# A change to a kernel

A Trainium2 kernel in raw Bass. Each change is traced through the code before it is run; then its result is given, and at the end why.

## The inputs

From the reference program:

~~~python
kernel_name = 'mk_recurrent_d2_jaxref_r8_34a7ce'
~~~

The reference program's inputs, by name, type and shape:

~~~text
L0_attn_x: float32 [4, 1024, 128]
L0_attn_k1: float32 [16, 128]
L0_attn_k2: float32 [16, 128]
L0_attn_k3: float32 [16, 128]
L0_attn_a1: float32 [16, 64, 1]
L0_attn_a2: float32 [16, 64, 1]
L0_attn_b1: float32 [16, 64, 1]
L0_attn_b2: float32 [16, 64, 1]
L0_attn_c: float32 [16, 64, 1]
L0_attn_value_weight: float32 [16, 128, 64]
L0_attn_output_weight: float32 [16, 128, 64]
L0_ffn_norm_w: float32 [128]
L0_ffn_w_macro: float32 [4, 128]
L0_ffn_w_micro: float32 [4, 2, 128]
L0_ffn_w1: float32 [8, 256, 128]
L0_ffn_w2: float32 [8, 128, 256]
L1_attn_rby: float32 [3]
L1_attn_Wq: float32 [128, 128]
L1_attn_bq: float32 [128]
L1_attn_Wk: float32 [128, 128]
L1_attn_bk: float32 [128]
L1_attn_Wv: float32 [128, 128]
L1_attn_bv: float32 [128]
L1_attn_Wo: float32 [128, 128]
L1_attn_bo: float32 [128]
L1_attn_ln_gamma: float32 [128]
L1_attn_ln_beta: float32 [128]
L1_ffn_wqkv: float32 [2, 128, 1536]
L1_ffn_q_scale: float32 [2, 64]
L1_ffn_k_scale: float32 [2, 64]
L1_ffn_wo: float32 [2, 512, 128]
L1_ffn_ln_g: float32 [2, 128]
L1_ffn_ln_b: float32 [2, 128]
L1_ffn_w1: float32 [2, 128, 682]
L1_ffn_b1: float32 [2, 682]
L1_ffn_w2: float32 [2, 341, 128]
L1_ffn_b2: float32 [2, 128]
~~~

## The kernel

This version passes the check below. Parts that the changes do not touch are left out, as marked.

~~~python
from contextlib import ExitStack
import numpy as np
import concourse.bass as bass
from concourse import mybir
from concourse.alu_op_type import AluOpType as ALU
ACT = mybir.ActivationFunctionType
F32 = mybir.dt.float32
BF16 = mybir.dt.bfloat16
I32 = mybir.dt.int32
AX = mybir.AxisListType.X
B, N, W = 4, 1024, 128
P = 128
T = N // P
HALF = 512
# ... lines 15 to 23 left out
GH, NGRP = 4, 4
PCS = 3
PARTS_W = 12
Q_STACK = ((0, 1, 2), (3, 4), (5,))
K_STACK = ((0, 3, 5), (1, 4), (2,))
# ... lines 29 to 38 stand in the diff
LAG = 4
EARLY = 1
DEPTH = 2
FU = 6
# ... lines 43 to 51 left out
def build(nc, d, out):
    with ExitStack() as ctx:
# ... lines 54 to 57 left out
        PS = ctx.enter_context(nc.psum_tensor("PS", [P, 8, HALF], F32))
# ... lines 59 to 63 left out
        ident, upper, ones = res["ident"], res["upper"], res["ones"]
# ... lines 65 to 85 left out
        xa, s1 = s_at, zz
# ... lines 87 to 96 left out
        def take(shape, dt=F32, at=None):
            n = int(np.prod(shape))
            words = n if dt == F32 else (n + 1) // 2
            if at is None:
                at = used[0]
                used[0] += words
            assert at + words <= 22272, (shape, at, words)
            v = arena[:, at:at + words]
            if dt == BF16:
                v = v.bitcast(BF16)
            names = " ".join(f"d{i}" for i in range(len(shape)))
            return v.rearrange(f"p ({names}) -> p {names}", **{f"d{i}": s for i, s in enumerate(shape)})
# ... lines 109 to 158 left out
        QS = take([NGRP, 2, N], BF16)
        KS = take([NGRP, 2, N], BF16)
        vaug = take([T, H1, 32])
        pb = take([8, N])
        qkf, qkr = [v[:].rearrange("p (q t) w -> p q (t w)", q=2) for v in (xf, tmp2)]
        qk3 = take([2, 3, N], BF16, route_end)
        on = tmp[:].rearrange("p t w -> p (t w)")
        den_t = tmp2[:].rearrange("p t w -> p (t w)")
        o_t = xT[:]
# ... lines 168 to 175 stand in the diff
        kT = take([4, WIN + N])
        qT = take([4, N])
        vl = take([T, INNER])
        vz = take([T, INNER])
# ... lines 180 to 192 left out
        after = used[0]
# ... lines 194 to 200 left out
        qk_b = flat[2:4]
        qk_sq = [[part[3], v[:].rearrange("p t w -> p (t w)")] for v in (xf, xn2)]
        used[0] = 4 * (WIN + N)
        gl = take([2, HALF])
        hg = take([3, N])
        names = """out_gone xnT_ps xnT lg clipped ex c3 c3T_ps c3T rs den_ps ab ab3 ab3T_ps ab3T v_ps vsb x_ps cv sm bx_ps bsb ax_ps t1 ub o s_ps s
        xr xrT_ps xrT rt rt_read rt_in rt_ex up_ps hs y ym z g0 xn2
        xa xaT_ps xaT q_ps k_ps v1_ps qkf bf1 r1 bf2 bf3 vaug scr_w0 scr_w1 qs_early qs_loaded0 qs_loaded1 qs_loaded2 qs_loaded3 mx_ps mx mtop mT_ps mrw msp m_scr m_row
        st_ps p pv on on_moved ot_ps tn ob_ps otn xab op_ps op_rd x2 s1
        sh_ps hsh0 hsh1 hcp_v hT_ps hT hT_late qkv_ps sq rotb rqe qkr kq_ps kq vl s_lps ml p_exp pn ssq ssq_ok rq0 rot vz ptd pt_ps pt o_lps olT ol_ps xf
        ffn_tile g_ps a_ps gl hg y2_ps xb gfin obuf
        cleared dve_step act_step arrive""".split()
        l0_names = names[1:names.index("xn2")]
        turn_names = ["out_gone", "cleared", "dve_step", "act_step", "arrive"]
        S = {n: sem(n) for n in names}
# ... lines 216 to 225 left out
        for k in range(2 * LOOPS):
            for e in range(E):
                if k in (1, 2) and e == 3:
                    up_ring.append(("xT", k + 1, 0))
                if k in (1, 2) and e == 4:
                    up_ring.append(("rt", k + 1, 0))
                for c in ((0, 1, 2, 3) if e == 0 else (2 * e + 2, 2 * e + 3) if e + 1 < E else ()):
                    up_ring.append(("up", k, c))
                if k == 3:
                    up_ring += [(v, 0, 0) for v in {5: ("xaT",), 6: ("q", "k"), 7: ("v",)}.get(e, ())]
        up_ring += [(v, 1, 0) for v in ("xaT", "q", "k", "v")]
# ... lines 237 to 264 stand in the diff
            return (1, 2 if l == 0 else 6)[i]
        def bc(v, shape, axis):
            return v.unsqueeze(axis).broadcast_to(shape)
        def meet(eng, b):
# ... lines 269 to 272 left out
        def _(sp):
# ... lines 274 to 279 left out
            for h in range(H1):
                sp.dma_start(d["scr_k"][h, STACK:STACK + PIECES_M], one_f[0:PIECES_M, 0]).then_inc(S0["one_w"], 16)
            sp.wait_ge(S0["one_w"], 16 * H1)
            scr_q, scr_k, scr_m = d["scr_q"], d["scr_k"], d["scr_m"]
            sp.dma_start(x_in[:], d["x"][0].rearrange("(t p) w -> p t w", p=P)).then_inc(x_loaded, 16)
            sp.sem_inc(S["out_gone"], 1)
            with sp.Fori(0, B) as b:
                x_next = d["x"][bass.ds(b + 1, 1)].rearrange("a (t p) w -> p (a t) w", p=P)
                ob_ = out[bass.ds(b, 1)].rearrange("a (t p) w -> p (a t) w", p=P)
                for hf in range(2):
                    cols = slice(HALF * hf, HALF * hf + HALF)
# ... lines 291 to 296 left out
                    if hf == 0:
                        sp.wait_ge(S["scr_w0"], 16 * PARTS_W)
                        sp.wait_ge(S["z"], 4 * E)
                        for r in range(2):
                            sp.dma_start(QS[64 * r:64 * r + STACK, 0, :, cols], stack_of(scr_q, 0, r)[:, :, cols])\
                                .then_inc(S["qs_early"], 16)
                            sp.dma_start(KS[64 * r:64 * r + STACK + PIECES_M, 0, :, cols],
                                         stack_of(scr_k, 0, r)[:, :, cols]).then_inc(S["qs_early"], 16)
                sp.wait_ge(S["scr_w1"], 16 * PARTS_W)
                def load_group(g):
                    for r in range(2):
# ... lines 308 to 328 stand in the diff
                            .then_inc(S["on_moved"], 16)
                sp.dma_start(QS[0:STACK, 0, :, HALF:N], stack_of(scr_q, 0, 0)[:, :, HALF:N]).then_inc(S["qs_loaded0"], 16)
                sp.dma_start(KS[0:STACK + PIECES_M, 0, :, HALF:N], stack_of(scr_k, 0, 0)[:, :, HALF:N])\
# ... lines 332 to 345 stand in the diff
                    for t in range(T):
                        sp.wait_ge(S["vl"], l * T + t + 1)
                        if l == 0 and t == 0:
                            sp.wait_ge(S["cleared"], 3)
# ... lines 350 to 378 left out
        def _(pool):
            with pool.Fori(0, B) as b:
# ... lines 381 to 392 left out
                pool.memset(vaug[:, :, :, DK:32], 1.0).then_inc(S["cleared"], 1)
                for k in range(2 * LOOPS):
                    half = slice(T // 2 * (k % 2), T // 2 * (k % 2) + T // 2)
                    for e in range(E - 1):
                        m = E * k + e
                        pool.wait_ge(S["ym"], m + 1)
                        if m:
                            pool.wait_ge(S["z"], m)
                        src = xn if k < 2 and e == 0 else zz
# ... lines 402 to 415 stand in the diff
                pool.wait_ge(S["cleared"], 2)
                pool.memset(vz[64:P, 0], 0.0).then_inc(S["cleared"], 1)
                pool.wait_ge(S["cleared"], 3)
# ... lines 419 to 444 left out
        def _(act):
# ... lines 446 to 461 left out
            with act.Fori(0, B) as b:
                link = stepper(act, S["act_step"])
                for i in range(2):
                    act.wait_ge(S["xnT_ps"], 4 * i + 4)
                    act.copy(xT[:, i * HALF:i * HALF + HALF], PS[:, 6 + i, :]).then_inc(S["xnT"], 1)
                act.wait_ge(S["clipped"], 1)
                act.activation(ex, cl, ACT.Exp).then_inc(S["ex"], 1)
                def move_v(c):
# ... lines 470 to 473 left out
                    act.copy(vsb[:, c % 2], pair(0)).then_inc(S["vsb"], 1)
# ... lines 475 to 479 left out
                act.copy(cross3T[0:PCS * H0], PS[0:PCS * H0, 2:4, :].rearrange("p a n -> p (a n)")).then_inc(S["c3T"], 1)
                move_v(0)
                act.wait_ge(S["ab3T_ps"], 1)
                act.copy(AB3T, pair(4)).then_inc(S["ab3T"], 1)
                act.wait_ge(S["bx_ps"], 1)
                act.copy(bsb[:, 0], pair(6)).then_inc(S["bsb"], 1)
                move_v(1)
                move_v(2)
                for c in range(1, CH):
# ... lines 489 to 491 left out
                    act.copy(bsb[:, c % 2], pair(4)).then_inc(S["bsb"], 1)
# ... lines 493 to 496 left out
                def rows_in(hf):
                    act.wait_ge(S["xaT_ps"], 4 * hf + 4)
                    act.copy(xT[:, HALF * hf:HALF * hf + HALF], PS[:, up_bank("xaT", hf, 0), :]).then_inc(S["xaT"], 1)
                def project(hf):
                    cols = slice(HALF * hf, HALF * hf + HALF)
                    act.wait_ge(S["q_ps"], hf + 1)
                    act.activation(qkf[:, 0], PS[:, up_bank("q", hf, 0), :], ACT.Identity, bias=bqc, scale=cq)\
                        .then_inc(S["qkf"], 1)
                    act.wait_ge(S["k_ps"], hf + 1)
                    act.activation(qkf[:, 1], PS[:, up_bank("k", hf, 0), :], ACT.Identity, bias=res["bk"][:, 0:1])\
                        .then_inc(S["qkf"], 1)
                    for qk in range(2):
                        act.wait_ge(S["qkf"], 2 * hf + qk + 1)
                        act.copy(qk3[:, qk, 0, cols], qkf[:, qk]).then_inc(S["bf1"], 1)
                def second_part(hf):
                    for qk in range(2):
                        act.wait_ge(S["r1"], 2 * hf + qk + 1)
                        act.copy(qk3[:, qk, 1, HALF * hf:HALF * hf + HALF], qkr[:, qk]).then_inc(S["bf2"], 1)
                for k in range(2 * LOOPS):
                    for e in range(E):
# ... lines 517 to 527 left out
                        if k == 0 and e == 0:
                            act.wait_ge(S["s_ps"], CH)
                            for i in range(2):
                                act.copy(s_at[:, 4 * i:4 * i + 4].rearrange("p t w -> p (t w)"), PS[:, 6 + i, :])\
                                    .then_inc(S["s"], 4)
                        if k in (1, 2) and e == 5:
                            half = slice(T // 2 * ((k + 1) % 2), T // 2 * ((k + 1) % 2) + T // 2)
# ... lines 535 to 549 left out
                for qk in range(2):
                    act.wait_ge(S["bf2"], 2 + qk + 1)
                    for slot in (K_STACK if qk else Q_STACK)[1]:
                        act.dma_start(d["scr_k" if qk else "scr_q"][:, DK * slot:DK * slot + DK, HALF:N],
                                      qk3[:, qk, 1, HALF:N]).then_inc(S["scr_w1"], 16)
                act.wait_ge(S["scr_w1"], 16 * PARTS_W)
                act.dma_start(QS[64:64 + STACK, 0, :, HALF:N], stack_of(d["scr_q"], 0, 1)[:, :, HALF:N])\
# ... lines 557 to 583 stand in the diff
                for l in range(DEPTH):
                    for i in range(2):
                        act.wait_ge(S["hT_ps"], 16 * l + 4 * i + 4)
                        act.copy(hT[0:64, i * HALF:i * HALF + HALF], PS[0:64, hT_bank(l, i), :]).then_inc(S["hT"], 1)
                    if l == 0:
                        act.wait_ge(S["cleared"], 3)
                    def keep(t):
                        u = l * T + t
                        act.wait_ge(S["kq_ps"], 2 * u + 1)
                        act.copy(qT[:, :, P * t:P * t + P], PS[:, 6, :].rearrange("p (c n) -> p c n", c=4)).then_inc(S["kq"], 1)
                        act.wait_ge(S["kq_ps"], 2 * u + 2)
                        act.copy(kT[:, :, WIN + P * t:WIN + P * t + P],
                                 PS[:, 7, :].rearrange("p (c n) -> p c n", c=4)).then_inc(S["kq"], 1)
                    for t in range(T + LAG + 1 - EARLY):
# ... lines 598 to 600 left out
                        if t < T:
# ... lines 602 to 605 left out
                            act.copy(vl[:, t], PS[:, 4 + t % 2, :]).then_inc(S["vl"], 1)
# ... lines 607 to 610 left out
                        if t == T:
                            act.activation(sc[0:1, 9:10], ident[0:1, 0:1], ACT.Exp)
                    for u in range(T + 4):
# ... lines 614 to 626 left out
                        if 2 <= u <= T + 1:
# ... lines 628 to 631 left out
                            act.copy(pt[:, m % 2, 0], PS[:, 4, :].rearrange("p (c n) -> p c n", c=4)).then_inc(S["pt"], 1)
                        if 3 <= u <= T + 2:
# ... lines 634 to 637 left out
                            act.copy(olT[:, q % 2], PS[:, 6, :].rearrange("p (c n) -> p c n", c=4))\
# ... lines 639 to 644 left out
                    act.activation(sc[0:1, 8:9], ident[0:1, 0:1], ACT.Gelu)
# ... lines 646 to 661 left out
        def _(dve):
# ... lines 663 to 673 left out
            link(dve.tensor_copy(identb[:], ident[:]))
# ... lines 675 to 678 left out
            for i in range(2):
                for c in range(CH):
# ... lines 681 to 685 left out
                    link(dve.tensor_scalar(u_k[:, n % 2], u_a[:, n % 2], MAGIC, MAGIC, ALU.add, ALU.subtract))
                    dve.tensor_tensor(u_a[:, n % 2], u_a[:, n % 2], u_k[:, n % 2], ALU.subtract)\
# ... lines 688 to 768 left out
            with dve.Fori(0, B) as b:
# ... lines 770 to 808 left out
                    link(dve.tensor_tensor(c2, c2, bc(res["before"][:], sq4, 1), ALU.mult))
# ... lines 810 to 840 left out
                dve.tensor_tensor(cross3[:, :, 2], rem, cross3[:, :, 1], ALU.subtract).then_inc(S["c3"], 1)
# ... lines 842 to 856 left out
                link(dve.tensor_tensor(rem2, AB, ab3[0], ALU.subtract))
                link(dve.tensor_copy(ab3[1], rem2))
                dve.tensor_tensor(ab3[2], rem2, ab3[1], ALU.subtract).then_inc(S["ab3"], 1)
                for c in range(CH):
# ... lines 861 to 867 left out
                    if c == CH - 1:
                        route_read(0, slice(0, T), PS[:, 1, 0:T * 12])
# ... lines 870 to 877 left out
                route_in(0, slice(0, T))
                route_out(0, slice(0, T))
                def last_z(k):
                    half = slice(T // 2 * (k % 2), T // 2 * (k % 2) + T // 2)
# ... lines 882 to 885 left out
                def gate(hf):
                    half = slice(T // 2 * hf, T // 2 * hf + T // 2)
# ... lines 888 to 893 left out
                def placed(hf):
                    half = slice(T // 2 * hf, T // 2 * hf + T // 2)
                    dve.wait_ge(S["xn2"], T // 2 * (hf + 1))
                    dve.tensor_tensor(xa[:, half], xn2[:, half], pe_tok[:, half], ALU.add).then_inc(S["xa"], 1)
                def values_in(hf):
                    dve.wait_ge(S["v1_ps"], hf + 1)
                    dve.wait_ge(S["cleared"], 1)
                    dve.tensor_tensor(vaug[:, 4 * hf:4 * hf + 4, :, 0:DK],
                                      PS[:, up_bank("v", hf, 0), :].rearrange("p (t h c) -> p t h c", t=4, c=DK),
                                      bc(res["bv"].rearrange("p (h c) -> p h c", c=DK), [P, 4, H1, DK], 1), ALU.add)\
                        .then_inc(S["vaug"], 1)
                def rest(hf):
                    for qk in range(2):
                        dve.wait_ge(S["bf1"], 2 * hf + qk + 1)
                        dve.tensor_tensor(qkr[:, qk], qkf[:, qk], qk3[:, qk, 0, HALF * hf:HALF * hf + HALF], ALU.subtract)\
                            .then_inc(S["r1"], 1)
                def third(hf):
                    cols = slice(HALF * hf, HALF * hf + HALF)
                    for qk in range(2):
                        dve.wait_ge(S["bf2"], 2 * hf + qk + 1)
                        dve.tensor_tensor(qk3[:, qk, 2, cols], qkr[:, qk], qk3[:, qk, 1, cols], ALU.subtract)\
                            .then_inc(S["bf3"], 1)
                for k in range(2 * LOOPS):
                    for e in range(E):
                        m = E * k + e
                        half = slice(T // 2 * (k % 2), T // 2 * (k % 2) + T // 2)
# ... lines 920 to 927 left out
                        if k in (1, 2):
                            nh = (k + 1) % 2
                            ts = range(T // 2 * nh, T // 2 * nh + T // 2)
                            nx = slice(ts[0], ts[-1] + 1)
# ... lines 932 to 948 left out
                gate(1)
                placed(1)
                values_in(0)
# ... lines 952 to 970 stand in the diff
                    half = T // 2 * GH
                    r = tok_r[:, half * i:half * i + half]
                    o = tok_o[:, half * DK * i:half * DK * (i + 1)].rearrange("p (q d) -> p q d", d=DK)
# ... lines 974 to 979 left out
                dve.wait_ge(S["on_moved"], 128 * (NGRP - 1))
# ... lines 981 to 985 left out
                dve.wait_ge(S["on"], HALVES)
# ... lines 987 to 1002 left out
                for l in range(DEPTH):
# ... lines 1004 to 1029 left out
                    for t in range(T + 1):
# ... lines 1031 to 1039 left out
                        if t >= 1:
                            k = t - 1
                            dve.wait_ge(S["sq"], u)
                            dve.tensor_reduce(ssq[:, k], qk_sq[l][k % 2].rearrange("p (h c) -> p h c", c=DL),
                                              AX, ALU.add).then_inc(S["ssq"], 1)
                        if 2 <= t and t % 2 == 0:
                            v = rqt[:, t - 2:t].rearrange("p t h -> p (t h)")
                            dve.wait_ge(S["ssq"], u)
                            dve.tensor_reduce(v, beside_floor(t - 2), AX, ALU.max)\
# ... lines 1049 to 1060 left out
                    for u in range(T + 6):
# ... lines 1062 to 1068 left out
                        if u < T:
# ... lines 1070 to 1073 left out
                            link(dve.tensor_reduce(ml[:, n % 2], sv, AX, ALU.max))
# ... lines 1075 to 1173 left out
        def _(pe):
            def mm(o, w, v, start=True, stop=True, **kw):
                return pe.matmul(o, w, v, start=start, stop=stop, **kw)
# ... lines 1177 to 1192 left out
            with pe.Fori(0, B) as b:
# ... lines 1194 to 1219 left out
                mm(PS[:, 5, 0:T * H0], ones[:], rsum, start=False).then_inc(S["den_ps"], 1)
# ... lines 1221 to 1231 left out
                def out_product(c):
                    pe.wait_ge(S["o"], c + 1)
                    for t in range(T):
                        ins = mm(PS[:, 6 + t // 4, W * (t % 4):W * (t % 4) + W], oT[:, c % 2, P * t:P * t + P],
                                 res["wo0"][:, c], start=(c == 0 and t % 4 == 0), stop=(c == CH - 1),
                                 skip_group_check=True)
                    ins.then_inc(S["s_ps"], 1)
                for c in range(CH):
# ... lines 1240 to 1244 left out
                    if c == CH - 2:
                        pe.wait_ge(S["vsb"], CH)
                        for t in range(T):
                            ins = mm(PS[:, 1, 12 * t:12 * t + 12], xr0T[:, P * t:P * t + P], res["w_route"][:])
# ... lines 1249 to 1256 left out
                def up_free(i):
                    if i >= 4:
                        kind, k, c = up_ring[i - 4]
                        if kind == "up":
                            pe.wait_ge(S["hs"], FC * k + c + 1)
                        elif kind == "xT":
                            pe.wait_ge(S["xrT"], k + 1)
                        elif kind == "rt":
                            pe.wait_ge(S["rt_read"], k)
                        elif kind == "xaT":
                            pe.wait_ge(S["xaT"], k + 1)
                        elif kind == "v":
                            pe.wait_ge(S["vaug"], k + 1)
                        else:
                            pe.wait_ge(S["qkf"], 2 * k + (2 if kind == "k" else 1))
                def up(k, c):
# ... lines 1273 to 1275 left out
                    mm(PS[:, up_bank("up", k, c), :], res["w1e"][:, P * c:P * c + P],
                       src[:, HALF * hf:HALF * hf + HALF]).then_inc(S["up_ps"], 1)
                def rows_of(hf):
                    up_free(up_at["xaT", hf, 0])
                    pe.wait_ge(S["xa"], hf + 1)
                    for t in range(4):
                        pe.transpose(PS[:, up_bank("xaT", hf, 0), P * t:P * t + P], xa[:, 4 * hf + t], ident[:])\
                            .then_inc(S["xaT_ps"], 1)
                def project(hf):
                    pe.wait_ge(S["xaT"], hf + 1)
                    for kind, w in (("q", res["wq"]), ("k", res["wk"])):
                        up_free(up_at[kind, hf, 0])
                        mm(PS[:, up_bank(kind, hf, 0), :], w[:], xT[:, HALF * hf:HALF * hf + HALF])\
                            .then_inc(S[kind + "_ps"], 1)
                def values_of(hf):
                    up_free(up_at["v", hf, 0])
                    for t in range(4):
                        ins = mm(PS[:, up_bank("v", hf, 0), W * t:W * t + W],
                                 xT[:, HALF * hf + P * t:HALF * hf + P * t + P], res["wv"][:])
                    ins.then_inc(S["v1_ps"], 1)
                def down(k, e):
# ... lines 1297 to 1302 left out
                    for t in range(T // 2):
                        for i in range(2):
                            c = 2 * e + i
                            ins = mm(PS[:, 4 + m % 4, W * t:W * t + W],
# ... lines 1307 to 1316 left out
                for k in range(2 * LOOPS):
                    if k >= 2:
                        pe.wait_ge(S["xrT"], k + 1)
                    for e in range(E):
                        if k in (1, 2) and e == 3:
                            up_free(up_at["xT", k + 1, 0])
                            hf = (k + 1) % 2
                            for t in range(T // 2):
                                pe.wait_ge(S["xr"], 4 + 4 * k + t + 1)
                                pe.transpose(PS[:, up_bank("xT", k + 1, 0), P * t:P * t + P],
                                             tmp2[:, T // 2 * hf + t], ident[:]).then_inc(S["xrT_ps"], 1)
                        if k in (1, 2) and e == 4:
# ... lines 1329 to 1331 left out
                            for t in range(T // 2):
                                ins = mm(PS[:, up_bank("rt", k + 1, 0), 12 * t:12 * t + 12],
# ... lines 1334 to 1345 left out
                rows_of(1)
                project(1)
                values_of(1)
                pe.wait_ge(S["vaug"], 2)
# ... lines 1350 to 1390 stand in the diff
                def to_rows(i):
                    pe.wait_ge(S["tn"], i + 1)
                    for t in range(4 * i, 4 * i + 4):
                        ins = mm(PS[MOVED:P, 6 + i, P * (t % 4):P * (t % 4) + P], tok_o[:, 32 * t:32 * t + 32], ident[:],
# ... lines 1395 to 1434 stand in the diff
                    for t in range(T):
                        ins = mm(PS[:, 6 + t // 4, W * (t % 4):W * (t % 4) + W], o_t[:, P * t:P * t + P], res["wo1"][:])
                    ins.then_inc(S["op_ps"], 1)
                for l in range(DEPTH):
# ... lines 1439 to 1443 left out
                    if l == 0:
                        pe.wait_ge(S["on"], HALVES)
                    def qkv(t):
# ... lines 1447 to 1450 left out
                        for i, bank in enumerate((2 * (t % 2), 2 * (t % 2) + 1, 4 + t % 2)):
                            ins = mm(PS[:, bank, :], hT[:, P * t:P * t + P], w[:, HALF * i:HALF * i + HALF])
                        ins.then_inc(S["qkv_ps"], 1)
                    def kq(t):
                        u = l * T + t
                        for i in range(2):
# ... lines 1457 to 1459 left out
                            for c in range(4):
                                ins = pe.transpose(PS[:, 6 + i, P * c:P * c + P],
                                                   qk_a[t % 6][:, HALF * i + P * c:HALF * i + P * c + P], ident[:])
                            ins.then_inc(S["kq_ps"], 1)
                    def scores(t):
# ... lines 1465 to 1471 left out
                        for r in range(2):
                            for b2 in range(2):
                                first = 0 if t == 0 and b2 == 0 else 1
                                mm(PS[64 * b2:64 * b2 + 64, 2 * (n % 2) + r, :].rearrange("p (c k) -> p c k", k=KEYS),
                                   identb[64 * r:64 * r + 64, 64 * r:64 * r + 64],
                                   bc(band[64 * r:64 * r + 64, first], [64, 4, KEYS], 1), stop=False,
                                   tile_position=(64 * r, 64 * b2))
                        for c in range(4):
                            for b2 in range(2):
                                for r in range(2):
                                    rows = slice(64 * r, 64 * r + 64)
                                    w = P * t + WIN * b2
                                    ins = mm(PS[64 * b2:64 * b2 + 64, 2 * (n % 2) + r, KEYS * c:KEYS * c + KEYS],
                                             qT[rows, c, w:w + WIN], kT[rows, c, w:w + KEYS], start=False,
                                             stop=(c == 3), tile_position=(64 * r, 64 * b2))
# ... lines 1487 to 1509 left out
                    for u in range(T + 4):
# ... lines 1511 to 1513 left out
                        if 3 <= u <= T + 2:
# ... lines 1515 to 1523 left out
                            for c in range(4):
                                for b2 in range(2):
                                    for r in range(2):
                                        h = 2 * c + r
                                        ins = mm(PS[64 * r:64 * r + 64, 6, P * c + 64 * b2:P * c + 64 * b2 + 64],
                                                 (vl if b2 else vz)[:, t, DL * h:DL * h + DL],
                                                 pt[:, m % 2, r, c, 64 * b2:64 * b2 + 64], tile_position=(0, 64 * r))
                            ins.then_inc(S["o_lps"], 1)
                        if 2 <= u <= T + 1:
                            m = n - 2
                            pe.wait_ge(S["pn"], m + 1)
                            for r in range(2):
                                if m:
                                    pe.wait_ge(S["ptd" if r else "pt"], m)
                                for c in range(4):
                                    ins = pe.transpose(PS[:, 4 + r, P * c:P * c + P], pl[:, m % 3, r, c], ident[:])
# ... lines 1540 to 1566 left out
                    def second(v):
# ... lines 1568 to 1570 left out
                        for t in (HI if hf else LO):
                            ins = mm(PS[:, 7 * hf, W * (t % 4):W * (t % 4) + W], hg[0:m, k, P * t:P * t + P],
                                     res["wf2"][0:m, l, k], start=(k == 0 and t % 4 == 0), stop=(k == 2),
                                     skip_group_check=True)
# ... lines 1575 to 1645 left out
def layouts(i):
    f = np.float32
    def rows(v):
# ... lines 1649 to 1683 left out
    for n, lo in (("b1a", 0), ("b1g", HID)):
# ... lines 1685 to 1689 left out
def kernel(**inputs):
# ... lines 1691 to 1697 left out
    d["scr_q"] = nc.dram_tensor("scr_q", (H1, STACK, N), BF16, kind="Internal").ap()
    d["scr_k"] = nc.dram_tensor("scr_k", (H1, STACK + PIECES_M, N), BF16, kind="Internal").ap()
    d["scr_m"] = nc.dram_tensor("scr_m", (2, PIECES_M, GH * HALF), BF16, kind="Internal").ap()
# ... lines 1701 to 1704 left out
~~~

## The check

Each version is built for the chip and then run in the instruction-level simulator with its race detector on. The run must end, and the outputs must be finite and agree with the reference within bounds. A version can fail by a data race, a semaphore race, a deadlock, NaN or inf, wrong values, a read of memory that it has not written, or a refusal by the build. The simulator fills memory that was never written with NaN and refuses most reads of bytes that still belong to an earlier tile.

## Change 1, to the kernel above

~~~diff
--- before.py
+++ after.py
@@ -29,10 +29,13 @@
 STACK = DK * 6
 PIECES_M = 2
 HALVES = 2 * NGRP
-UNITS = HALVES * T
-MPH = 32
-AHEAD = MPH + 6
-CATCH_UP = 8
+BLOCKS = 2 * HALVES
+QB = HALF // 2
+STEPS = BLOCKS * T
+MPB = 2 * (QB // P) * GH
+MAXIMA = BLOCKS * MPB
+ROWS = GH * QB // P
+AHEAD = 2 * MPB + 2
 HL, DL, WIN = 8, 64, 64
 INNER = HL * DL
 HID = W * 4 * 2 // 3
@@ -168,8 +171,8 @@
         MOVED = DK * GH * (NGRP - 1)
         tok_all = x_in[:].rearrange("p t w -> p (t w)")
         tok_o, tok_r = tok_all[:, 0:32 * T], tok_all[:, 32 * T:(32 + GH) * T]
-        mxp = take([2, GH, T // 2, 2])
-        mtop = take([2, MPH // 2])
+        mxp = take([2, GH, QB // P, 2])
+        mtop = take([2, ROWS])
         msp = take([2, PIECES_M, P], BF16)
         mrw = take([2, P])
         used[0] = 0
@@ -237,28 +240,30 @@
         up_at = {v: i for i, v in enumerate(up_ring)}
         def up_bank(kind, k, c):
             return up_at[kind, k, c] % 4
+        def max_at(m):
+            if m < 2 * MPB:
+                return m // 8 % 2, m // 4 % 2, m // 2 % 2, m // MPB
+            return m // MPB, m // 8 % 2, m // 4 % 2, m // 2 % 2
+        def maxima_by(blk):
+            return (MPB + MPB // 2, 2 * MPB)[blk] if blk < 2 else MPB * (blk + 1)
+        def row_after(blk):
+            return maxima_by(blk) + (2 if blk < BLOCKS - 1 else 0)
+        row_at = {row_after(blk): blk for blk in range(BLOCKS)}
         ring = []
-        for h in range(HALVES):
-            for n in range(MPH):
-                ring.append(("mx", h, n))
-                if n == 1 and 2 <= h:
-                    ring.append(("mT", h - 1, 0))
-            if h == 0 or h == HALVES - 1:
-                ring.append(("mT", h, 0))
+        for m in range(MAXIMA):
+            ring.append(("mx", m))
+            if m + 1 in row_at:
+                ring.append(("mT", row_at[m + 1]))
         ring_at = {v: i for i, v in enumerate(ring)}
-        def max_of(h, n):
-            if h == 0:
-                return n // 4 % 4, n // 16, n // 2 % 2
-            return n // 8, n // 2 % 2, n // 4 % 2
-        def ring_bank(kind, h, n):
-            i = ring_at[kind, h, n]
-            return i % 8 if i < MPH else 5 + i % 3
+        def ring_bank(kind, n):
+            i = ring_at[kind, n]
+            return i % 8 if i < maxima_by(0) else 5 + i % 3
         ring_last, bank_user = [], {}
         for i, v in enumerate(ring):
             ring_last.append(bank_user.get(ring_bank(*v)))
             bank_user[ring_bank(*v)] = v
         def ahead(n):
-            return AHEAD + 2 * n + min(2 * (n // 3), CATCH_UP)
+            return AHEAD + 2 * n
         def stack_of(v, g, r):
             return v[GH * g:GH * g + GH].rearrange("(s r) i n -> r i s n", r=2)[r]
         def hT_bank(l, i):
@@ -308,21 +313,21 @@
                         sp.dma_start(QS[64 * r:64 * r + STACK, g], stack_of(scr_q, g, r)).then_inc(S["qs_loaded%d" % g], 16)
                         sp.dma_start(KS[64 * r:64 * r + STACK + PIECES_M, g], stack_of(scr_k, g, r))\
                             .then_inc(S["qs_loaded%d" % g], 16)
-                def load_max(h):
-                    g, hq = h // 2, h % 2
-                    sp.wait_ge(S["msp"], 2 * (h + 1))
-                    if h >= 2:
-                        sp.wait_ge(S["m_row"], 32 * h)
-                    sp.dma_start(scr_m[h % 2].rearrange("i (r c) -> r i c", c=P), msp[0:MPH // 2, h % 2])\
-                        .then_inc(S["m_scr"], 16)
-                    sp.wait_ge(S["m_scr"], 16 * (h + 1))
-                    rows = scr_m[h % 2].rearrange("i (s r n) -> r i s n", r=2, n=HALF)
+                def load_max(blk):
+                    g, q4 = blk // 4, blk % 4
+                    sp.wait_ge(S["msp"], 2 * (blk + 1))
+                    if blk >= 2:
+                        sp.wait_ge(S["m_row"], 32 * blk)
+                    maxes = scr_m[blk % 2][:, 0:GH * QB]
+                    sp.dma_start(maxes.rearrange("i (r c) -> r i c", c=P), msp[0:ROWS, blk % 2]).then_inc(S["m_scr"], 16)
+                    sp.wait_ge(S["m_scr"], 16 * (blk + 1))
+                    rows = maxes.rearrange("i (s r n) -> r i s n", r=2, n=QB)
                     for r in range(2):
-                        sp.dma_start(QS[64 * r + STACK:64 * r + STACK + PIECES_M, g, :, HALF * hq:HALF * hq + HALF],
+                        sp.dma_start(QS[64 * r + STACK:64 * r + STACK + PIECES_M, g, :, QB * q4:QB * q4 + QB],
                                      rows[r]).then_inc(S["m_row"], 16)
-                def move_out(g):
+                def move_out(g, heads):
                     sp.wait_ge(S["on"], 2 * g + 2)
-                    for j in range(GH):
+                    for j in heads:
                         h = GH * g + j
                         sp.dma_start(o_t[DK * h:DK * h + DK], on[32 * j:32 * j + DK]).then_inc(S["on_moved"], 16)
                         sp.dma_start(den_t[DK * h:DK * h + DK], on[32 * j + DK:32 * j + 2 * DK])\
@@ -332,14 +337,14 @@
                     .then_inc(S["qs_loaded0"], 16)
                 sp.wait_ge(S["qs_loaded0"], 16 * 4)
                 load_group(1)
-                for h in range(HALVES):
-                    if h == HALVES - 1:
-                        move_out(NGRP - 2)
-                    load_max(h)
-                    if h in (0, 2):
-                        load_group(2 + h // 2)
-                    if h >= 3 and h % 2 == 1 and h < HALVES - 1:
-                        move_out((h - 3) // 2)
+                for blk in range(BLOCKS):
+                    load_max(blk)
+                    if blk in (1, 5):
+                        load_group(2 + blk // 4)
+                    if blk in (6, 10, 13):
+                        move_out((blk - 6) // 3, (0, 1))
+                    if blk in (7, 11, 14):
+                        move_out((blk - 7) // 3, (2, 3))
                 for n in l0_names:
                     sp.sem_clear(S[n])
                 for l in range(DEPTH):
@@ -402,14 +407,14 @@
                         pool.tensor_tensor(zz[:, half], src[:, half], ym[:, m % 4], ALU.add).then_inc(S["z"], 1)
                 pool.wait_ge(S["xaT_ps"], T)
                 pool.tensor_tensor(s1[:], xa[:], bc(res["bo"][:], [P, T, W], 1), ALU.add).then_inc(S["xab"], 1)
-                for h in range(HALVES):
-                    rows = slice(0, MPH // 2)
-                    pool.wait_ge(S["mrw"], h + 1)
-                    if h >= 2:
-                        pool.wait_ge(S["m_scr"], 16 * (h - 1))
-                    pool.tensor_copy(msp[rows, h % 2, 0], mrw[rows, h % 2]).then_inc(S["msp"], 1)
-                    pool.wait_ge(S["msp"], 2 * h + 1)
-                    pool.tensor_tensor(msp[rows, h % 2, 1], mrw[rows, h % 2], msp[rows, h % 2, 0], ALU.subtract)\
+                for blk in range(BLOCKS):
+                    rows = slice(0, ROWS)
+                    pool.wait_ge(S["mrw"], blk + 1)
+                    if blk >= 2:
+                        pool.wait_ge(S["m_scr"], 16 * (blk - 1))
+                    pool.tensor_copy(msp[rows, blk % 2, 0], mrw[rows, blk % 2]).then_inc(S["msp"], 1)
+                    pool.wait_ge(S["msp"], 2 * blk + 1)
+                    pool.tensor_tensor(msp[rows, blk % 2, 1], mrw[rows, blk % 2], msp[rows, blk % 2, 0], ALU.subtract)\
                         .then_inc(S["msp"], 1)
                 pool.wait_ge(S["on"], HALVES)
                 pool.memset(kT[:, :, 0:WIN], 0.0).then_inc(S["cleared"], 1)
@@ -557,27 +562,26 @@
                     .then_inc(S["qs_loaded0"], 16)
                 act.dma_start(KS[64:64 + STACK + PIECES_M, 0, :, HALF:N], stack_of(d["scr_k"], 0, 1)[:, :, HALF:N])\
                     .then_inc(S["qs_loaded0"], 16)
-                def rows_out(h):
-                    rows = slice(0, MPH // 2)
-                    act.wait_ge(S["mT_ps"], h + 1)
-                    if h >= 2:
-                        act.wait_ge(S["msp"], 2 * (h - 1))
-                    act.copy(mrw[rows, h % 2], PS[rows, ring_bank("mT", h, 0), 0:P]).then_inc(S["mrw"], 1)
+                def rows_out(blk):
+                    rows = slice(0, ROWS)
+                    act.wait_ge(S["mT_ps"], blk + 1)
+                    if blk >= 2:
+                        act.wait_ge(S["msp"], 2 * (blk - 1))
+                    act.copy(mrw[rows, blk % 2], PS[rows, ring_bank("mT", blk), 0:P]).then_inc(S["mrw"], 1)
                 rows_out(0)
-                for n in range(2 * UNITS + 3):
-                    if n < 2 * UNITS:
+                rows_out(1)
+                for n in range(STEPS + 3):
+                    if n < STEPS:
                         act.wait_ge(S["st_ps"], n + 1)
                         if n >= 8:
-                            act.wait_ge(S["pv"], n // 2 - 3)
+                            act.wait_ge(S["pv"], n - 7)
                         act.activation(pb[:, n % 8], pair(2 * (n % 2)), ACT.Exp).then_inc(S["p"], 1)
-                        for h in range(1, HALVES):
-                            last = MPH * (h + 1) + (1 if h < HALVES - 1 else -1)
-                            if ahead(n) <= last < ahead(n + 1):
-                                rows_out(h)
+                        if ahead(n + 1) in row_at:
+                            rows_out(row_at[ahead(n + 1)])
                     if n >= 16 and n % 16 == 2:
                         h = n // 16 - 1
                         g, hq = h // 2, h % 2
-                        act.wait_ge(S["pv"], T * (h + 1))
+                        act.wait_ge(S["pv"], 2 * T * (h + 1))
                         if g and hq == 0:
                             act.wait_ge(S["on_moved"], 128 * g)
                         act.copy(on[:, HALF * hq:HALF * hq + HALF], PS[:, 4, :]).then_inc(S["on"], 1)
@@ -952,19 +956,19 @@
                 rest(1)
                 values_in(1)
                 third(1)
-                for h in range(HALVES):
-                    for n in range(MPH):
-                        t, hf, s = max_of(h, n)
-                        j = 2 * s + n % 2
-                        dve.wait_ge(S["mx_ps"], h * MPH + n + 1)
-                        dve.tensor_reduce(mxp[:, h % 2, j, t, hf:hf + 1], PS[:, ring_bank("mx", h, n), :], AX, ALU.max)\
-                            .then_inc(S["mx"], 1)
-                    dve.wait_ge(S["mx"], (h + 1) * MPH)
-                    if h >= 2:
-                        dve.wait_ge(S["mT_ps"], h - 1)
-                    dve.tensor_reduce(mtop[:, h % 2], mxp[:, h % 2].rearrange("p j t f -> p (j t) f"), AX, ALU.max)\
-                        .then_inc(S["mtop"], 1)
-                dve.wait_ge(S["msp"], 2 * HALVES)
+                for m in range(MAXIMA):
+                    blk, t, s, hf = max_at(m)
+                    j = 2 * s + m % 2
+                    dve.wait_ge(S["mx_ps"], m + 1)
+                    dve.tensor_reduce(mxp[:, blk % 2, j, t, hf:hf + 1], PS[:, ring_bank("mx", m), :], AX, ALU.max)\
+                        .then_inc(S["mx"], 1)
+                    if m + 1 == maxima_by(blk):
+                        dve.wait_ge(S["mx"], m + 1)
+                        if blk >= 2:
+                            dve.wait_ge(S["mT_ps"], blk - 1)
+                        dve.tensor_reduce(mtop[:, blk % 2], mxp[:, blk % 2].rearrange("p j t f -> p (j t) f"), AX, ALU.max)\
+                            .then_inc(S["mtop"], 1)
+                dve.wait_ge(S["msp"], 2 * BLOCKS)
                 def token_norm(i):
                     dve.wait_ge(S["ot_ps"], i + 1)
                     v = PS[:, 6 + i, :].rearrange("p (q c) -> p q c", c=32)
@@ -1350,41 +1354,37 @@
                 pe.wait_ge(S["qkf"], 4)
                 def ring_free(i):
                     if ring_last[i]:
-                        kind, h, n = ring_last[i]
-                        if kind == "mx":
-                            pe.wait_ge(S["mx"], MPH * h + n + 1)
-                        else:
-                            pe.wait_ge(S["mrw"], h + 1)
+                        kind, n = ring_last[i]
+                        pe.wait_ge(S["mx" if kind == "mx" else "mrw"], n + 1)
                 def maxima(lo, hi):
-                    for m in range(lo, min(hi, MPH * HALVES), 2):
-                        h, n = m // MPH, m % MPH
-                        g, hq = h // 2, h % 2
-                        t, hf, s = max_of(h, n)
-                        if h == 0 and n == 0:
+                    for m in range(lo, min(hi, MAXIMA), 2):
+                        blk, t, s, hf = max_at(m)
+                        g, q4 = blk // 4, blk % 4
+                        if m == 0:
                             pe.wait_ge(S["qs_early"], 16 * 4)
-                        if h == 0 and n == MPH // 2:
+                        if m == MPB:
                             pe.wait_ge(S["qs_loaded0"], 16 * 4)
-                        if n == 0 and hq == 0 and h:
+                        if m and m % (4 * MPB) == 0:
                             pe.wait_ge(S["qs_loaded%d" % g], 16 * 4)
                         for r in range(2):
-                            ring_free(ring_at["mx", h, n + r])
-                        q0 = HALF * hq + P * t
+                            ring_free(ring_at["mx", m + r])
+                        q0 = QB * q4 + P * t
                         for r in range(2):
                             rows = slice(64 * r, 64 * r + STACK)
-                            mm(PS[:, ring_bank("mx", h, n + r), :], QS[rows, g, s, q0:q0 + P],
+                            mm(PS[:, ring_bank("mx", m + r), :], QS[rows, g, s, q0:q0 + P],
                                KS[rows, g, s, HALF * hf:HALF * hf + HALF], tile_position=(64 * r, 0))\
                                 .then_inc(S["mx_ps"], 1)
-                        for k in (h - 1, h):
-                            if ring_at.get(("mT", k, 0)) == ring_at["mx", h, n + 1] + 1:
-                                ring_free(ring_at["mT", k, 0])
-                                pe.wait_ge(S["mtop"], k + 1)
-                                pe.transpose(PS[0:MPH // 2, ring_bank("mT", k, 0), 0:P], mtop[:, k % 2], ident[:])\
-                                    .then_inc(S["mT_ps"], 1)
+                        if m + 2 in row_at:
+                            k = row_at[m + 2]
+                            ring_free(ring_at["mT", k])
+                            pe.wait_ge(S["mtop"], k + 1)
+                            pe.transpose(PS[0:ROWS, ring_bank("mT", k), 0:P], mtop[:, k % 2], ident[:])\
+                                .then_inc(S["mT_ps"], 1)
                 def to_tokens(i):
                     pe.wait_ge(S["on"], HALVES - 1 + i)
                     if i == 0:
-                        pe.wait_ge(S["mx"], MPH * HALVES)
-                        pe.wait_ge(S["mrw"], HALVES)
+                        pe.wait_ge(S["mx"], MAXIMA)
+                        pe.wait_ge(S["mrw"], BLOCKS)
                     for t in range(4 * i, 4 * i + 4):
                         ins = pe.transpose(PS[:, 6 + i, P * (t % 4):P * (t % 4) + P], on[:, P * t:P * t + P], ident[:])
                     ins.then_inc(S["ot_ps"], 1)
@@ -1395,40 +1395,38 @@
                                  tile_position=(0, MOVED))
                     ins.then_inc(S["ob_ps"], 1)
                 maxima(0, ahead(0))
-                for n in range(2 * UNITS + 3):
-                    if n < 2 * UNITS:
-                        u, st = n // 2, n % 2
-                        h, kt = u // T, u % T
-                        g, hq = h // 2, h % 2
+                for n in range(STEPS + 3):
+                    if n < STEPS:
+                        blk, kt = n // T, n % T
+                        g, q4 = blk // 4, blk % 4
                         maxima(ahead(n), ahead(n + 1))
-                        if n % 16 == 0:
-                            pe.wait_ge(S["m_row"], 32 * (h + 1))
+                        if kt == 0:
+                            pe.wait_ge(S["m_row"], 32 * (blk + 1))
                         if n >= 2:
                             pe.wait_ge(S["p"], n - 1)
-                        for r in range(2):
-                            rows = slice(64 * r, 64 * r + STACK + PIECES_M)
-                            ins = mm(PS[:, 2 * (n % 2) + r, :], KS[rows, g, st, P * kt:P * kt + P],
-                                     QS[rows, g, st, HALF * hq:HALF * hq + HALF], tile_position=(64 * r, 0))
+                        for s in range(2):
+                            for r in range(2):
+                                rows = slice(64 * r, 64 * r + STACK + PIECES_M)
+                                ins = mm(PS[:, 2 * (n % 2) + r, QB * s:QB * s + QB], KS[rows, g, s, P * kt:P * kt + P],
+                                         QS[rows, g, s, QB * q4:QB * q4 + QB], tile_position=(64 * r, 0),
+                                         skip_group_check=True)
                         ins.then_inc(S["st_ps"], 1)
-                    if n == 2 * UNITS - 12:
+                    if n == STEPS - 12:
                         to_tokens(0)
-                    if n == 2 * UNITS - 3:
+                    if n == STEPS - 3:
                         to_rows(0)
                     if n >= 3:
-                        u, i = (n - 3) // 2, (n - 3) % 2
-                        h, k = u // T, u % T
-                        if i == 0:
-                            pe.wait_ge(S["p"], 2 * u + 2)
-                        if k == 0 and i == 0 and h:
-                            pe.wait_ge(S["on"], h)
+                        blk, k = (n - 3) // T, (n - 3) % T
+                        pe.wait_ge(S["p"], n - 2)
+                        if k == 0 and blk % 2 == 0 and blk:
+                            pe.wait_ge(S["on"], blk // 2)
+                        c0 = QB * (blk % 2)
                         for j in range(GH):
-                            c = HALF * (j % 2) + HALF // 2 * i
-                            ins = mm(PS[32 * j:32 * j + 32, 4, HALF // 2 * i:HALF // 2 * i + HALF // 2],
-                                     vaug[:, k, GH * (h // 2) + j], pb[:, (2 * u + j // 2) % 8, c:c + HALF // 2],
-                                     start=(k == 0 and i == 0), stop=(k == T - 1), tile_position=(0, 32 * j),
-                                     skip_group_check=True)
-                        if i == 1:
-                            ins.then_inc(S["pv"], 1)
+                            c = HALF * (j % 2) + QB * (j // 2)
+                            ins = mm(PS[32 * j:32 * j + 32, 4, c0:c0 + QB], vaug[:, k, GH * (blk // 4) + j],
+                                     pb[:, (n - 3) % 8, c:c + QB], start=(k == 0), stop=(k == T - 1),
+                                     tile_position=(0, 32 * j), skip_group_check=True)
+                        ins.then_inc(S["pv"], 1)
                 pe.wait_ge(S["p"], NGRP * T * GH)
                 def out_products():
                     pe.wait_ge(S["otn"], 3)
~~~

### Trace

1. The diff in order.
   - Constants: `BLOCKS`=16, `QB`=256, `STEPS`=128, `MPB`=16, `MAXIMA`=256, `ROWS`=8, `AHEAD`=34.
   - Buffers `mxp` and `mtop` are resized.
   - Helpers `max_at`, `maxima_by`, `row_after`, `row_at`, `ring`, `ring_bank` and `ahead` set maxima order and PSUM banks.
   - SP: `load_max(blk)` (`msp`, `scr_m`, QS max rows; `m_scr`, `m_row`), `move_out(g, heads)`, and their schedule.
   - Pool: the `msp` split per block.
   - ACT: `rows_out(blk)`, the exp loop, the `pv` counts.
   - DVE: reductions into `mxp` and `mtop`.
   - PE: `ring_free`, `maxima`, `to_tokens` waits, score matmuls split by s, PV matmuls on bank 4 per block, `pv` once per step.

2. Maxima order. For m<32, `max_at` gives blk 0 at m=0..7 and 16..23, and blk 1 at 8..15 and 24..31, with hf=m//16. `maxima_by` gives 24, 32, 48, ..., 256. At m=23 the block is 0 and at m=31 it is 1, so each `mtop` reduction fires for its own block. K columns 512 and up are first used at m=16, where `if m == MPB` waits on `qs_loaded0`. Q columns of blocks 0 and 1 are 0..511, the early part. Groups 1, 2 and 3 start at m=64, 128 and 192, each with its wait. This closes.

3. Ring and banks. `row_at` is {26:0, 34:1, 50:2, ..., 242:14, 256:15}, all even, so `m + 2` finds each key. Ring entries 0..23 use banks 0..7, later ones use 5..7. Could the first scores in banks 0..3 meet an unread maximum? PE at n=0 waits on `m_row`, which comes after `mtop` of block 0, which follows `mx`>=24. Banks 0..4 hold only entries below 24, so this closes. `mT` of block 0 is i=26, bank 7. Its next user is i=29, which waits `mrw`>=1. ACT gives that in `rows_out(0)`.

4. Layout of the maxima. `mxp` is (j,t,f), so `mtop` row 2j+t transposes to 8 partitions of 128 values. The flat index is 256j+128t+c, with j=2s+r. `"i (s r n) -> r i s n"` with n=256 reads that order. The sizes are 4*256=1024=8*128. `mtop` slots wait for `mT_ps`>=blk-1, and `mxp` slot 0 is rewritten at m=32, which PE issues after the transpose that waited `mtop`>=1. Correct.

5. Scores and PV. Scores put (r,s) at 512r+256s in `pb`, and PV reads `HALF * (j % 2) + QB * (j // 2)`, the same place. Does `start=(k == 0)` of an odd block spoil the even block's half of bank 4? The Trainium skill's PSUM page says the flag clears written bits and not data, and the even half has had its k=7 matmul by then. The same holds for s=1 after s=0 in a score bank. The two row tiles use different banks. This closes.

6. Exp and PV counts. Step n of ACT waits `pv`>=n-7, which covers the reader of slot n%8 at step n-8. PE waits `p`>=n-2 for PV of n-3, and `p`>=n-1 for the score bank. `on` for h is copied at n=16(h+1)+2 after `pv`>=16(h+1), which PE reaches at that same step. PE's next even block waits `on`>=blk//2 at step 16h'+3, after issuing its scores. The last copy is at n=130. No cycle here.

7. Transpose schedule. ACT handles key 36+2n at step n: block 2 at n=7, block b at 8b-9, block 15 at 110. PE emits the same transpose in step n before its scores. Block b's rows are needed at n=8b. `move_out(0)` at block 6 needs `on`>=2 (n=34), which needs rows through block 4. Its heads 2 and 3 follow block 7, whose rows leave ACT at n=47, ahead of the `on_moved`>=128 wait at n=50. Block 11 at n=79 is ahead of 82, and block 14 at n=103 is ahead of 114. `to_tokens(0)` at 116 follows `on`=7 at 114 and `mrw`=16 at 110. No deadlock.

8. Semaphore `m_row`. Each block gives two DMAs of 16. PE waits `pe.wait_ge(S["m_row"], 32 * (blk + 1))`, so 32 at n=0. Can increments of block 1 count toward that 32? SP's only guard is `if blk >= 2: sp.wait_ge(S["m_row"], 32 * blk)`. Block 1 has none.

9. What else could hold block 1's row DMAs back? They need `msp`>=4 and `m_scr`>=32. `msp`>=4 needs `mrw`>=2, which is `rows_out(1)`, now placed before ACT's loop. That needs `mT_ps`>=2, emitted at m=32, and `maxima(0, ahead(0))` runs m=0..32 before PE reaches its n=0 wait. `m_scr`>=32 counts the write of `scr_m[1]`, not the `m_row` increments of the two row loads of block 0. None of these steps depends on `m_row`.

10. In the former schedule, `mT` of half 1 stood after ("mx", 2, 1), that is m=65. `ahead(0)` was 38, so PE issued it only after passing its wait for 32. That transitive order kept the second pair of DMAs behind the wait. The change moves key 34 to before the wait, so the order is lost.

11. Does queue order rescue it? All four row DMAs are issued from SP. The Trainium skill's DMA page says completion is not FIFO per issuing engine, and that two DMAs in flight sharing one semaphore can fill the count before the earlier one has landed. So `m_row`>=32 can be met by parts of four DMAs, with increments totalling 64. The wait and the increments of block 1 are unordered.

12. Later blocks. Block 2 waits 64 before its DMAs, block 3 waits 96, and so on, so one block at most is outstanding there. PE's wait for 64 at n=8 cannot be filled by block 2, since SP had itself required 64. Only the first wait is ambiguous. `m_scr` is waited on after every DMA, so it is clean. `on_moved` for group g+1 cannot rise before ACT passes 128*(g+1), since `on` must rise first.

13. Forecast. Indices, banks, layouts and progress all close. The open fault is the `m_row` wait at n=0, which block 1's DMAs may help to meet. It stands on the dependency graph in every schedule. The consequent QS read rests on the same ambiguous wait, so a semaphore race is the expected first report.

Verdict before the run: it fails with a semaphore race (chance of passing: 10 in 100).

### Result

The version failed with a semaphore race.

~~~text
SemaphoreRace: SP (I-171) increments semaphore 168:m_row from 32 to 48 and is not ordered after PE (I-5380)'s wait for it >= 32, which can be met by SP (I-166) (incremented it to 16), SP (I-167) (incremented it to 32) and also by SP (I-167) (incremented it to 32) and this update: on hardware the wait may pass after either.
~~~

## Trying a fix

Steps 8 to 11 already found this fault: PE (I-5380) is the n=0 wait for `m_row` >= 32, SP (I-166) and SP (I-167) are block 0's row DMAs, and SP (I-171), from 32 to 48, is block 1's first. Block 1 needs the guard that blocks 2 and up have.

~~~diff
--- before.py
+++ after.py
@@ -317,5 +317,5 @@
                     g, q4 = blk // 4, blk % 4
                     sp.wait_ge(S["msp"], 2 * (blk + 1))
-                    if blk >= 2:
+                    if blk >= 1:
                         sp.wait_ge(S["m_row"], 32 * blk)
                     maxes = scr_m[blk % 2][:, 0:GH * QB]
~~~

SP now waits for both row DMAs of block 0 before it issues anything of block 1, so block 1's increments come after the ones that PE's wait for 32 counts. The new wait depends only on DMAs that SP has already issued, so it cannot close a cycle, and no count or buffer changes. What remains is a second fault that the first report hid, perhaps in the split PSUM banks or in left-out lines. Chance of passing: 88 in 100.

The patched version passed the check.

The run confirms that ordering block 1's row DMAs after both of block 0's clears the report, and that no second fault was hidden in the simulator; the patched version was not run on a chip. The patch cures the fault. It gives up the overlap of block 1's `scr_m[1]` write with block 0's row loads. For block 1 the wait could also stand just before the `for r in range(2)` loop.

## Why change 1 failed

The deciding rule is that an increment which a wait did not count is safe if it is ordered after that wait, or after the increments that the wait counted. Before the change the first order held, through the place of half 1's transpose. The patch supplies the second.

The Trainium skill's DMA page says two in-flight DMAs sharing a semaphore can fill the count early, but here SP waits for `m_scr`>=32 before it issues block 1's row DMAs. By its rule for k, a two-partition row DMA uses at most 2 engines, and the sequencer posts the other 14 or more immediately.

The trace in hindsight. The forecast was right, and by the real cause. Steps 8 to 10 decided it, and they hold. The failing run confirms the ambiguity at the first wait. The patched version leaves the later waits as they were and passes, which supports step 12's claim that they are unambiguous. No data race on `QS` was reported. The patched version also keeps the layouts, banks and schedule of steps 2 to 7, which supports their closure in the simulator only.

To carry over. When a pipeline is deepened so that a producer's next block may start before the consumer's wait for the current one, check whether the next DMAs increment the same semaphore without being ordered after that wait or after the increments it counts, and name the wait that used to order them.
